# Window zeroing and group placement in the query phase of a hand-scheduled graph layer kernel

A Trainium2 kernel in raw Bass, reviewed for correctness before it was run.

## The reference

~~~python
import numpy as np
import jax
import jax.numpy as jnp
def _softmax(x, axis=-1):
    return jax.nn.softmax(x, axis=axis)
def _gelu(x):
    return jax.nn.gelu(x, approximate=True)
def _silu(x):
    return jax.nn.silu(x)
def _sigmoid(x):
    return jax.nn.sigmoid(x)
def _layernorm(x, axis=-1, eps=1e-05):
    m = jnp.mean(x, axis=axis, keepdims=True)
    v = jnp.var(x, axis=axis, keepdims=True)
    return (x - m) / jnp.sqrt(v + eps)
def _scatter_add(tgt, idx, src, axis=0):
    return tgt.at[idx].add(src)
def _segment_sum(src, seg, n):
    return jax.ops.segment_sum(src, seg, n)
kernel_name = 'mk_gps_d1_gnn_r8_99052b'
def setup_inputs(seed: int=0):
    np.random.seed(seed)
    _w = jnp.asarray
    def _rec_inputs():
        import jax
        import jax.numpy as jnp
        _gk = jax.random.key(seed)
        x = -7.329e-05 + 0.9999 * jax.random.normal(jax.random.fold_in(_gk, 1), (1250, 1024), jnp.float32)
        _s = jax.random.randint(jax.random.fold_in(_gk, 2), (20000,), 0, 1250, jnp.int32)
        _d = jax.random.randint(jax.random.fold_in(_gk, 3), (20000,), 0, 1250, jnp.int32)
        _loop = jnp.arange(1250, dtype=jnp.int32)
        src = jnp.concatenate([_s, _d, _loop])
        dst = jnp.concatenate([_d, _s, _loop])
        _o = jnp.argsort(dst, stable=True)
        src = src[_o]
        dst = dst[_o]
        edge_weight = -0.000130211 + 0.031236 * jax.random.normal(jax.random.fold_in(_gk, 12), (41250,), jnp.float32)
        return (x, src, dst, edge_weight)
    x, src, dst, edge_weight = _rec_inputs()
    def _L0_gnn_setup():
        import jax, jax.numpy as jnp
        import numpy as np
        INDIM = 1024
        OUTDIM = 1024
        NNZ = 8192
        N = 6250
        key = jax.random.key(seed)
        k1, k2, k3, k4, k5 = jax.random.split(key, 5)
        x = jax.random.normal(k1, (N, INDIM), dtype=jnp.float32)
        stdv = np.sqrt(6.0 / (INDIM + OUTDIM))
        nnz_weight = jax.random.uniform(k2, (NNZ,), dtype=jnp.float32, minval=-stdv, maxval=stdv)
        bias = jax.random.normal(k3, (OUTDIM,), dtype=jnp.float32) * 0.02
        row = jax.random.randint(k4, (NNZ,), 0, OUTDIM, dtype=jnp.int64)
        col = jax.random.randint(k5, (NNZ,), 0, INDIM, dtype=jnp.int64)
        edge_index = jnp.stack([row, col])
        return {'x': x, 'nnz_weight': nnz_weight, 'bias': bias, 'edge_index': edge_index}
    _L0_gnn_all = _L0_gnn_setup()
    _L0_gnn_in = {k: v for k, v in _L0_gnn_all.items() if k in ('bias',)}
    del _L0_gnn_all
    def _L0_mix_setup():
        import jax, jax.numpy as jnp
        import numpy as np
        DIM = 1024
        HEADS = 16
        DHEAD = DIM // HEADS
        EPS_NORM = 1e-06
        EPS_DEN = 1e-06
        def rmsnorm(x, w):
            xf = x.astype(jnp.float32)
            return (w * xf * jax.lax.rsqrt(jnp.mean(xf * xf, axis=-1, keepdims=True) + EPS_NORM)).astype(x.dtype)
        key = jax.random.key(seed)
        ks = jax.random.split(key, 6)
        b, n = (4, 512)
        x = jax.random.normal(ks[0], (b, n, DIM), dtype=jnp.float32)
        W_qkv = jax.random.normal(ks[1], (DIM, 3 * DIM), dtype=jnp.float32) * DIM ** (-0.5)
        qn_w = jnp.ones((DIM,), dtype=jnp.float32)
        kn_w = jnp.ones((DIM,), dtype=jnp.float32)
        W_out = jax.random.normal(ks[2], (DIM, DIM), dtype=jnp.float32) * DIM ** (-0.5)
        b_out = jnp.zeros((DIM,), dtype=jnp.float32)
        return {'x': x, 'W_qkv': W_qkv, 'qn_w': qn_w, 'kn_w': kn_w, 'W_out': W_out, 'b_out': b_out}
    _L0_mix_all = _L0_mix_setup()
    _L0_mix_in = {k: v for k, v in _L0_mix_all.items() if k in ('W_qkv', 'qn_w', 'kn_w', 'W_out', 'b_out')}
    del _L0_mix_all
    def _L0_ffn_setup():
        import jax, jax.numpy as jnp
        import numpy as np
        B, S, D = (1, 256, 1024)
        I = 256
        E = 8
        K = 2
        LIMIT = 7.0
        ALPHA = 1.702
        EPS = 1e-05
        def _swiglu(h):
            x_glu = jnp.minimum(h[..., ::2], LIMIT)
            x_lin = jnp.clip(h[..., 1::2], -LIMIT, LIMIT)
            return x_glu * jax.nn.sigmoid(ALPHA * x_glu) * (x_lin + 1.0)
        def _moe(t, gate_w, gate_b, mlp1_w, mlp1_b, mlp2_w, mlp2_b):
            T = t.shape[0]
            logits = t @ gate_w + gate_b
            top_v, top_i = jax.lax.top_k(logits, K)
            probs = jax.nn.softmax(top_v, axis=-1)
            w = jnp.zeros((T, E), t.dtype).at[jnp.arange(T)[:, None], top_i].set(probs)
            def body(acc, ew):
                w1, b1, w2, b2, we = ew
                h = _swiglu(t @ w1 + b1)
                y = h @ w2 + b2
                return (acc + we[:, None] * y, None)
            acc0 = jnp.zeros((T, t.shape[1]), t.dtype)
            acc, _ = jax.lax.scan(body, acc0, (mlp1_w, mlp1_b, mlp2_w, mlp2_b, w.T))
            return acc
        key = jax.random.key(seed)
        ks = jax.random.split(key, 4)
        s = 0.02
        return {'x': jax.random.normal(ks[0], (B, S, D), jnp.float32), 'norm_scale': jnp.ones((D,), jnp.float32), 'gate_w': jax.random.normal(ks[1], (D, E), jnp.float32) * s, 'gate_b': jnp.zeros((E,), jnp.float32), 'mlp1_w': jax.random.normal(ks[2], (E, D, 2 * I), jnp.float32) * s, 'mlp1_b': jnp.zeros((E, 2 * I), jnp.float32), 'mlp2_w': jax.random.normal(ks[3], (E, I, D), jnp.float32) * s, 'mlp2_b': jnp.zeros((E, D), jnp.float32)}
    _L0_ffn_all = _L0_ffn_setup()
    _L0_ffn_in = {k: v for k, v in _L0_ffn_all.items() if k in ('norm_scale', 'gate_w', 'gate_b', 'mlp1_w', 'mlp1_b', 'mlp2_w', 'mlp2_b')}
    del _L0_ffn_all
    return {'x': x, 'src': src, 'dst': dst, 'edge_weight': edge_weight, 'L0_gnn_bias': _L0_gnn_in['bias'], 'L0_mix_W_qkv': _L0_mix_in['W_qkv'], 'L0_mix_qn_w': _L0_mix_in['qn_w'], 'L0_mix_kn_w': _L0_mix_in['kn_w'], 'L0_mix_W_out': _L0_mix_in['W_out'], 'L0_mix_b_out': _L0_mix_in['b_out'], 'L0_ffn_norm_scale': _L0_ffn_in['norm_scale'], 'L0_ffn_gate_w': _L0_ffn_in['gate_w'], 'L0_ffn_gate_b': _L0_ffn_in['gate_b'], 'L0_ffn_mlp1_w': _L0_ffn_in['mlp1_w'], 'L0_ffn_mlp1_b': _L0_ffn_in['mlp1_b'], 'L0_ffn_mlp2_w': _L0_ffn_in['mlp2_w'], 'L0_ffn_mlp2_b': _L0_ffn_in['mlp2_b']}
def reference(x, src, dst, edge_weight, L0_gnn_bias, L0_mix_W_qkv, L0_mix_qn_w, L0_mix_kn_w, L0_mix_W_out, L0_mix_b_out, L0_ffn_norm_scale, L0_ffn_gate_w, L0_ffn_gate_b, L0_ffn_mlp1_w, L0_ffn_mlp1_b, L0_ffn_mlp2_w, L0_ffn_mlp2_b):
    import jax
    import jax.numpy as jnp
    def _L0_gnn_ref(x, nnz_weight, bias, edge_index):
        import jax, jax.numpy as jnp
        import numpy as np
        INDIM = 1024
        OUTDIM = 1024
        NNZ = 8192
        N = 6250
        row, col = (edge_index[0], edge_index[1])
        W = jnp.zeros((OUTDIM, INDIM), dtype=nnz_weight.dtype).at[row, col].add(nnz_weight)
        return x @ W.T + bias
    def _L0_mix_ref(x, W_qkv, qn_w, kn_w, W_out, b_out):
        import jax, jax.numpy as jnp
        import numpy as np
        DIM = 1024
        HEADS = 16
        DHEAD = DIM // HEADS
        EPS_NORM = 1e-06
        EPS_DEN = 1e-06
        def rmsnorm(x, w):
            xf = x.astype(jnp.float32)
            return (w * xf * jax.lax.rsqrt(jnp.mean(xf * xf, axis=-1, keepdims=True) + EPS_NORM)).astype(x.dtype)
        b, n, _ = x.shape
        qkv = x @ W_qkv
        q, k, v = jnp.split(qkv, 3, axis=-1)
        q = rmsnorm(q, qn_w)
        k = rmsnorm(k, kn_w)
        def split_heads(t):
            return t.reshape(b, n, HEADS, DHEAD).transpose(0, 2, 1, 3)
        q, k, v = map(split_heads, (q, k, v))
        q = jax.nn.relu(q).astype(jnp.float32)
        k = jax.nn.relu(k).astype(jnp.float32)
        v = v.astype(jnp.float32)
        kv = jnp.einsum('bhnd,bhne->bhde', k, v)
        out = jnp.einsum('bhnd,bhde->bhne', q, kv)
        k_sum = k.sum(axis=2)
        normalizer = jnp.einsum('bhnd,bhd->bhn', q, k_sum) + EPS_DEN
        out = out / normalizer[..., None]
        out = out.transpose(0, 2, 1, 3).reshape(b, n, DIM)
        return out @ W_out + b_out
    def _L0_ffn_ref(x, norm_scale, gate_w, gate_b, mlp1_w, mlp1_b, mlp2_w, mlp2_b):
        import jax, jax.numpy as jnp
        import numpy as np
        B, S, D = (1, 256, 1024)
        I = 256
        E = 8
        K = 2
        LIMIT = 7.0
        ALPHA = 1.702
        EPS = 1e-05
        def _swiglu(h):
            x_glu = jnp.minimum(h[..., ::2], LIMIT)
            x_lin = jnp.clip(h[..., 1::2], -LIMIT, LIMIT)
            return x_glu * jax.nn.sigmoid(ALPHA * x_glu) * (x_lin + 1.0)
        def _moe(t, gate_w, gate_b, mlp1_w, mlp1_b, mlp2_w, mlp2_b):
            T = t.shape[0]
            logits = t @ gate_w + gate_b
            top_v, top_i = jax.lax.top_k(logits, K)
            probs = jax.nn.softmax(top_v, axis=-1)
            w = jnp.zeros((T, E), t.dtype).at[jnp.arange(T)[:, None], top_i].set(probs)
            def body(acc, ew):
                w1, b1, w2, b2, we = ew
                h = _swiglu(t @ w1 + b1)
                y = h @ w2 + b2
                return (acc + we[:, None] * y, None)
            acc0 = jnp.zeros((T, t.shape[1]), t.dtype)
            acc, _ = jax.lax.scan(body, acc0, (mlp1_w, mlp1_b, mlp2_w, mlp2_b, w.T))
            return acc
        Bx, Sx, Dx = x.shape
        ms = jnp.mean(x * x, axis=-1, keepdims=True)
        t = (x * jax.lax.rsqrt(ms + EPS) * norm_scale).reshape(Bx * Sx, Dx)
        y = _moe(t, gate_w, gate_b, mlp1_w, mlp1_b, mlp2_w, mlp2_b)
        return x + y.reshape(Bx, Sx, Dx)
    edge_index = jnp.stack([src, dst])
    xn = _layernorm(x, axis=-1)
    x = x + _L0_gnn_ref(xn, edge_weight, L0_gnn_bias, edge_index) + _L0_mix_ref(xn[None], L0_mix_W_qkv, L0_mix_qn_w, L0_mix_kn_w, L0_mix_W_out, L0_mix_b_out)[0]
    x = x + _L0_ffn_ref(_layernorm(x, axis=-1)[None], L0_ffn_norm_scale, L0_ffn_gate_w, L0_ffn_gate_b, L0_ffn_mlp1_w, L0_ffn_mlp1_b, L0_ffn_mlp2_w, L0_ffn_mlp2_b)[0]
    return x
_drawn_inputs = setup_inputs
def setup_inputs(seed=0):
    import zlib
    import numpy as np
    out = dict(_drawn_inputs(seed))
    spreads = {'L0_mix_qn_w': (1.0, 0.6),
     'L0_mix_kn_w': (1.0, 0.6),
     'L0_mix_b_out': (0.0, 0.1),
     'L0_ffn_norm_scale': (1.0, 0.546),
     'L0_ffn_gate_b': (0.0, 0.317),
     'L0_ffn_mlp1_b': (0.0, 0.798),
     'L0_ffn_mlp2_b': (0.0, 0.1)}
    factors = {'L0_gnn_bias': 2.721}
    for name, (base, spread) in spreads.items():
        noise = np.random.default_rng([zlib.crc32(name.encode()), seed]).standard_normal(out[name].shape)
        drawn = base * np.exp(spread * noise) if base else spread * noise
        out[name] = jnp.asarray(drawn.astype(out[name].dtype))
    for name, factor in factors.items():
        out[name] = (out[name] * factor).astype(out[name].dtype)
    return out
~~~

## The kernel before

This version passed the check below.

Parts that the change does not touch are left out, as marked.

~~~python
from contextlib import ExitStack
import concourse.bass as bass
from concourse import mybir
F32 = mybir.dt.float32
F16 = mybir.dt.float16
I32 = mybir.dt.int32
U32 = mybir.dt.uint32
ALU = mybir.AluOpType
ACT = mybir.ActivationFunctionType
AX = mybir.AxisListType
ENG = mybir.EngineType
P = 128
N, D = 1250, 1024
TT = 125
NT = N // TT
KT = D // P
HEADS = 16
PAIRS = HEADS // 2
AT_UNITS = PAIRS * NT // 2
E, HID = 8, 256
BIAS = 2 * HID + D
NE = 41250
CHUNKS = -(-NE // P)
LAST_ROWS = CHUNKS - 2 * P
WIN = 16
WINDOWS = D // WIN
G = 8
KV_GROUPS = 4 * (NT - 2)
GROUPS = -(-(CHUNKS + WINDOWS - 1) // G)
STEPS = (GROUPS + 2) * G
Q_GROUPS = GROUPS - KV_GROUPS
assert Q_GROUPS == 17
GRP = [(0, 418), (418, 416), (834, 416)]
GW = 418
AW = 2 * TT
PIECE = 2048
N_PIECE_Q, N_PIECE_O, N_PIECE_E = 4, 4, 3
PIECES = 32
EARLY = 2 * NT + 2
HALF = PIECE // 2
QUARTER = PIECE // 4
QUARTERS = 4 * (PIECES - EARLY)
assert QUARTERS == 4 * NT
BLOCKS = (2 * N + E * (P - 1)) // P
SX = 32.0
SW = 256.0
ST = 16.0
SKV = 256.0
SQ = 128.0
FOLD = SX / (SQ * SKV)
EPS_LN, EPS_Q, EPS_T = 1e-5, 1e-6, 1e-5
XNT_AT = 0
A_AT = 40000
B_AT = A_AT + 65536
C_AT = B_AT + 32768
S_AT = C_AT + 32768
TOP = 212800
def build_gps_layer(nc, x, edges, gnn_bias, w_qkv, qn_w, kn_w, w_flat, b_out,
                    norm_scale, gate_w, gate_b, mlp1_b, mlp2_b, out):
    scratch = lambda name, shape, dt: nc.dram_tensor(name, shape, dt, kind="Internal").ap()
# ... lines 61 to 63 left out
    with ExitStack() as ctx:
        arena = ctx.enter_context(nc.sbuf_tensor("arena", [P, TOP // 4], F32))
        bank = [ctx.enter_context(nc.psum_tensor(f"bank{b}", [P, 512], F32)) for b in range(6)]
        windows = ctx.enter_context(nc.psum_tensor("windows", [P, G * P], F32))
        bank += [windows[:, 0:512], windows[:, 512:1024]]
        sem = lambda name: ctx.enter_context(nc.semaphore(name))
# ... lines 70 to 84 left out
        class Place:
            def __init__(self, at, end):
                self.at, self.end = at, end
            def __call__(self, shape, dt=F32):
# ... lines 89 to 95 left out
        S = Place(S_AT, TOP)
# ... lines 97 to 132 left out
        C = Place(C_AT, S_AT)
# ... lines 134 to 147 left out
        B = Place(B_AT, C_AT)
# ... lines 149 to 160 left out
        T = Place(table_at, TOP)
# ... lines 162 to 172 left out
        Q = Place(stage_at, after_quarter)
# ... lines 174 to 179 left out
        C = Place(C_AT, S_AT)
        bias = C([3 * BIAS])
        T = C
# ... lines 183 to 191 left out
        W = Place(A_AT + 40000, A_AT + 40000 + 8 * D)
# ... lines 193 to 195 left out
        R = Place(24576, A_AT)
# ... lines 197 to 215 left out
        table_mm = sem("table_mm"); table_step = sem("table_step"); table_read = sem("table_read"); table_done = sem("table_done")
        knw_in = sem("knw_in"); qn_in = sem("qn_in"); qn_ready = sem("qn_ready"); acc_zero = sem("acc_zero"); win_zero = sem("win_zero")
        t_whole = sem("t_whole");
        kv_mm = sem("kv_mm"); k_sq = sem("k_sq"); kw_ready = sem("kw_ready"); k_hi = sem("k_hi"); k_lo = sem("k_lo")
        k_ss = sem("k_ss"); k_sd = sem("k_sd"); k_rs = sem("k_rs"); v_hi = sem("v_hi")
        v_lo = sem("v_lo"); kv_used = sem("kv_used")
        hot_ready = sem("hot_ready"); hot_key = sem("hot_key"); step_mm = sem("step_mm"); acc_done = sem("acc_done")
        dve_step = sem("dve_step"); act_step = sem("act_step"); pool_step = sem("pool_step")
        kv_zero = sem("kv_zero"); kvn_ready = sem("kvn_ready"); kvt_psum = sem("kvt_psum"); kvt_hi = sem("kvt_hi"); kvt_ready = sem("kvt_ready")
# ... lines 225 to 255 left out
        START = 1
        class Steps:
# ... lines 258 to 263 left out
            def enter(self, i, per):
                self.start = self.base + self.n if not hasattr(self, "start") else self.start
                self.base, self.n, self.per = self.start + i * per, 0, per
            def leave(self, iters):
# ... lines 268 to 272 left out
        def tok(i, n=TT):
            return bass.ds(i * TT, n)
        x_rows = x.rearrange("(i p) d -> i p d", p=TT)
        t_rows = t_dram.rearrange("(i p) d -> i p d", p=TT)
        base_rows = out[0:N].rearrange("(i p) d -> i p d", p=TT)
        kv_rows = w_qkv.rearrange("(k p) c -> p k c", p=P)
        def wkv_part(l, m):
            q, below = divmod(m, 2)
            return wkv[:, l, 4 * below:4 * below + 4, q * 512:(q + 1) * 512]
        def wide_part(m):
            return wide[m % 4].rearrange("p (k c) -> p k c", k=4)
        HALVES_OF = [0, 4] + [5] * (NT - 2)
        assert sum(HALVES_OF) == 2 * EARLY
        def halves(i):
            a = sum(HALVES_OF[0:i])
            return list(range(a, a + HALVES_OF[i]))
        def half_rows(ref, n):
            return ref[n // 2, :, n % 2 * HALF:(n % 2 + 1) * HALF]
        def xt_bank(i, half):
            return {(0, 0): 1, (0, 1): 2, (1, 1): 3}.get((i, half), 0)
        Q_AT = {}
        for u in range(11):
            if u in (1, 3, 5, 7, 9, 10):
                Q_AT[u, "mid"] = KV_GROUPS + len(Q_AT)
            Q_AT[u, "end"] = KV_GROUPS + len(Q_AT)
        assert len(Q_AT) == Q_GROUPS
        FIRST_SPLIT = 11
        FIRST_RANKS = NT - 3
        def splits(unit):
            return range(max(3 * (unit - FIRST_SPLIT), 0), min(3 * (unit - FIRST_SPLIT) + 3, KT))
        def tile_dma(eng, to, frm, s):
            for a, b in ((0, 112), (112, TT)):
                eng.dma_start(to[a:b], frm[a:b]).then_inc(s, 16)
        def row_of(rows3, i):
            return rows3[bass.ds(i, 1)].rearrange("o p d -> (o p) d")
        def folds(u):
            return range(8 * u // 3, 8 * (u + 1) // 3)
        QUARTERS_OF = {2: 6, 3: 5, 4: 5, 5: 5, 6: 5, 7: 5, 8: 5, 9: 4}
        first_quarter = {i: sum(QUARTERS_OF[m] for m in range(2, i)) for i in QUARTERS_OF}
        assert sum(QUARTERS_OF.values()) == QUARTERS
        def quarters(i, a=0, b=None):
            n = QUARTERS_OF[i]
            return range(first_quarter[i] + a, first_quarter[i] + (n if b is None else min(b, n)))
        def fold_bank(n):
            return (3, 4, 6)[n % 3]
        def unit_bank(unit):
            return (5, 7)[unit % 2] if unit < 4 else 2 + unit % 2
        SQUARES = (7, 2, 4)
        block = ctx.enter_context(nc.Block())
        @block.sync
        def _(sp):
# ... lines 324 to 327 left out
            def load_wkv(m):
                q, below = divmod(m, 2)
                if m >= 4:
                    sp.wait_ge(wkv_lo, m - 3)
# ... lines 332 to 346 left out
            def ask(n):
                if n < 2:
                    sp.wait_ge(wkv_lo, 8)
                else:
                    sp.wait_ge(piece_done, n - 1)
                sp.dma_start(stage[n % 2], half_rows(w_flat, n)).then_inc(stage_in[n % 2], 16)
# ... lines 353 to 486 left out
        def _(pool):
# ... lines 488 to 497 left out
            pool.iota(step_iota, [[1, STEPS]], base=0, channel_multiplier=0,
                      allow_small_or_imprecise_dtypes=True).then_inc(consts, 1)
            pool.iota(col_iota, [[1, P], [0, 2]], base=0, channel_multiplier=0,
                      allow_small_or_imprecise_dtypes=True).then_inc(consts, 1)
            pool.memset(zeros, 0.0).then_inc(consts, 1)
            for tile_, v in ((eps_x, EPS_LN / (SX * SX)), (eps_k, EPS_Q * 65536.0), (eps_den, 64e-12 * EPS_Q),
                             (eps_b, EPS_LN), (eps_t, EPS_T / (ST * ST))):
# ... lines 505 to 515 left out
            for a in (0, 64):
                pool.memset(head_mask[a:a + 64, a:a + 64], 1.0).then_inc(kv_zero, 1)
            def attend_lo(j, g, unit):
                pool.wait_ge(at_hi, unit + 1)
                pool.tensor_tensor(ut16[:, j, bass.ds(2 * g + 1, 1), :].rearrange("p o n -> p (o n)"), att[j % 2],
                                   ut16[:, j, bass.ds(2 * g, 1), :].rearrange("p o n -> p (o n)"), ALU.subtract).then_inc(at_done, 1)
# ... lines 522 to 550 left out
            pool.wait_ge(m_mm, 2 * KT)
            pool.iota(e_iota, [[0, NT], [1, E]], base=0, channel_multiplier=0, allow_small_or_imprecise_dtypes=True).then_inc(rank_iota, 1)
            pool.iota(place_iota, [[1, P]], base=0, channel_multiplier=0, allow_small_or_imprecise_dtypes=True).then_inc(rank_iota, 1)
            mix_out(NT - 3, 1)
            mix_out(NT - 2, 0)
# ... lines 556 to 558 left out
            for tile_, pattern, mult in ((b_iota, [[1, BLOCKS]], 0), (token_f, [[TT, NT]], 1), (spare_row, [[1, 1]], 1)):
                pool.iota(tile_, pattern, base=1 if tile_ is token_f else N + 1 if tile_ is spare_row else 0, channel_multiplier=mult,
                          allow_small_or_imprecise_dtypes=True).then_inc(route_iota, 1)
            for e in range(E - 1):
                for c, at in enumerate(([o // 2 for o in slot_off], [0, BIAS, 2 * BIAS])):
# ... lines 564 to 572 left out
            def add_block(b, s):
                pool.tensor_copy(to_idx[s], to_of[:, bass.ds(b, 1)]).then_inc(to_ready, 1)
                pool.wait_ge(to_ready, b + 1)
                pool.wait_ge(y_scaled, b + 1)
                if not (isinstance(b, int) and b == 0):
                    pool.wait_ge(y_added, 16 * b)
                apart(pool)
# ... lines 580 to 604 left out
        def _(pe):
# ... lines 606 to 609 left out
            def first_counts():
                pe.wait_ge(table_step, 1)
                for r in range(3):
                    for q in range(r):
                        pe.matmul(bank[7][:, r:r + 1], ones[0:rows_of[q], :], n_win[0:rows_of[q], q:q + 1], start=(q == 0), stop=False)
                    mm = pe.matmul(bank[7][:, r:r + 1], upper[0:rows_of[r], :], n_win[0:rows_of[r], r:r + 1], start=(r == 0), stop=True)
                mm.then_inc(table_mm, 1)
            def table_column(c, b):
                terms = ((dst8, src_hi), (lo_c,), (ew_hi, ew_lo), (None,))[c]
                for r in range(3):
                    n = rows_of[r]
                    for term in terms:
                        lhs, rhs = (ones16[0:n, :], win_pick) if c == 3 else (term[0:n, r, :], pick)
                        mm = pe.matmul(bank[b][:, 0:STEPS], lhs, rhs[0:n, r, :], start=(r == 0 and term is terms[0]), stop=(r == 2 and term is terms[-1]))
                mm.then_inc(table_mm, 1)
            def xt_half(i, half):
# ... lines 626 to 629 left out
            def kv_unit(i, b, c0, lower=None):
                for k in range(KT):
                    if k == KT // 2 and lower is not None:
                        pe.wait_ge(wkv_lo, lower)
                        if lower == 2:
                            pe.wait_ge(xt_done, 2)
                    for n, (l, r) in enumerate(((0, 0), (0, 1), (1, 0))):
                        mm = pe.matmul(bank[b][0:TT, :], xt[:, l, k, tok(i)], wkv[:, r, k, c0:c0 + 512],
                                       start=(k == 0 and n == 0), stop=(k == KT - 1 and n == 2))
                mm.then_inc(kv_mm, 1)
            def kv_sums():
                for p in range(PAIRS):
                    for l, r in ((0, 0), (0, 1), (1, 0)):
                        mm = pe.matmul(bank[3 + p // 3][:, (p % 3) * 130:(p % 3) * 130 + 129], kt_[l][0:TT, p * P:(p + 1) * P],
                                       vt_[r][0:TT, p, 0:129], start=False, stop=False, skip_group_check=True)
                mm.then_inc(kv_used, 1)
            def step_slots(n):
                _, slot = nc.values_load_multi_w_load_instructions(
                    slot_at[0:1, bass.ds(n * G, G)], engines=(ENG.PE,), min_val=0, max_val=(G - 1) * P,
                    skip_runtime_bounds_check_because="the windows of a group are consecutive")
                return slot
            def steps(n, zero_with=None, slot=None):
                h = n % 2
                if slot is None:
                    slot = step_slots(n)
                pe.wait_ge(hot_ready, n + 1)
                if zero_with is None:
                    pe.wait_ge(win_zero, n + 1)
                else:
                    pe.wait_ge(acc_done, START + n)
                    for half in range(2):
                        pe.matmul(bank[6 + half], zeros, zero_with, start=True, stop=False, skip_group_check=True)
                for j in range(G):
                    lo, key_hi, key_lo = (one_hot[h][:, m, :].rearrange("p (a k j) -> p a k j", a=G // 2, j=2)[:, j // 2, :, j % 2] for m in range(3))
                    o = windows[:, bass.ds(slot[j], P)]
                    pe.matmul(o, key_hi, lo, start=False, stop=False, skip_group_check=True)
                    mm = pe.matmul(o, key_lo, lo, start=False, stop=False, skip_group_check=True)
                mm.then_inc(step_mm, 1)
            pe.wait_ge(xn_first, 1)
            xt_half(0, 0)
            xt_half(0, 1)
            pe.wait_ge(xt_done, 1)
            pe.wait_ge(wkv_lo, 1)
            kv_unit(0, 0, 0, lower=2)
            pe.wait_ge(wkv_lo, 3)
            kv_unit(0, 1, 512, lower=4)
            pe.wait_ge(wkv_lo, 5)
            kv_unit(0, 2, 1024, lower=6)
            pe.wait_ge(xn_ready, 1)
            pe.wait_ge(kw_ready, 1)
            xt_half(1, 0)
            xt_half(1, 1)
            pe.wait_ge(wkv_lo, 7)
# ... lines 683 to 687 left out
            for b in range(3):
                pe.matmul(bank[3 + b][:, :], zeros, any_kv, start=True, stop=False, skip_group_check=True)
            pe.wait_ge(v_lo, 2)
            kv_sums()
# ... lines 692 to 707 left out
            for i in range(2, NT):
# ... lines 709 to 711 left out
                if i == 2:
                    pe.wait_ge(table_done, 1)
                slot = step_slots(n)
                pe.wait_ge(v_lo, 2 * i)
                kv_sums()
                steps(n, slot=slot)
                kv_unit(i, 1, 512)
                steps(n + 1)
                if i + 1 < NT:
                    pe.wait_ge(xn_ready, i + 1)
                    pe.wait_ge(kw_ready, 2 * i + 1)
                    xt_half(i + 1, 0)
                kv_unit(i, 2, 1024)
                steps(n + 2)
                if i + 1 < NT:
                    pe.wait_ge(xt_done, 2 * i + 3)
                    xt_half(i + 1, 1)
                pe.wait_ge(kw_ready, 2 * i + 2)
                kv_unit(i, 1, 1536)
                steps(n + 3)
            def kv_turn():
                pe.wait_ge(kvn_ready, 1)
                for p in range(PAIRS):
                    mm = pe.transpose(bank[3 + p // 4][:, (p % 4) * P:(p % 4 + 1) * P], kvn[:, p, :], ident)
                mm.then_inc(kvt_psum, 1)
            def wo_fold(n):
                k, half = divmod(n, 2)
                if n == 0:
                    pe.wait_ge(kvt_ready, 1)
                    for hl in range(2):
                        pe.wait_ge(wo_in[hl], 16 * N_PIECE_O)
                if n >= 3:
                    pe.wait_ge(m_done, n - 2)
                for c, (l, r) in enumerate(((0, 0), (0, 1), (1, 0))):
                    mm = pe.matmul(bank[fold_bank(n)][:, :], kvt[:, l, k * P:(k + 1) * P], wo[:, r, k, half * 512:half * 512 + 512], start=(c == 0), stop=(c == 2))
                mm.then_inc(m_mm, 1)
            def sums_of_squares(g):
                pe.wait_ge(q_split, START + 3 * (KT - 1) + g + 1)
                pe.matmul(bank[SQUARES[g]][:, 0:GRP[g][1]], ones, qss[:, g, 0:GRP[g][1]], start=True, stop=True).then_inc(eps_mm, 1)
            def attend_unit(j, g, unit, early=False):
                if early:
                    pe.wait_ge(eps_ready, 1)
                if unit >= 2:
                    pe.wait_ge(at_f, START + unit - 1)
                pe.matmul(bank[unit_bank(unit)][:, 0:AW], head_mask, ut[:, j, g * AW:(g + 1) * AW], start=True, stop=True).then_inc(at_mm, 1)
            any_x = xt[:, 0, 0, 0:512]
            def q_units(t, first=False, last=False):
                for u in range(6):
                    h, g = divmod(u, 3)
                    a, n = GRP[g]
                    if g == 0:
                        pe.wait_ge(wq_in[h], 32 * (t + 1))
                    pe.wait_ge(q_evac, START + 6 * t + (max(u - 2, 0) if isinstance(t, int) and t == 0 else u - 2))
                    for k in range(KT):
                        if k == KT // 2 and (6 * t + u, "mid") in Q_AT:
                            steps(Q_AT[6 * t + u, "mid"], any_x)
                        if last and u >= 4 and k == KT // 2:
                            attend_unit(2 * u - 8, 0, 2 * u - 8, early=True)
                        for c, (l, r) in enumerate(((0, 0), (1, 0), (0, 1))):
                            mm = pe.matmul(bank[u % 3][:, 0:n], wq[h][:, l, k, :], xt[:, r, k, a:a + n],
                                           start=(k == 0 and c == 0), stop=(k == KT - 1 and c == 2))
                    mm.then_inc(q_mm, 1)
                    if first and u == 0:
                        pe.wait_ge(v_lo, 2 * NT)
                        kv_sums()
                    if (6 * t + u, "end") in Q_AT:
                        steps(Q_AT[6 * t + u, "end"], any_x)
                    if first and u == 2:
                        kv_turn()
                    if last:
                        for f in folds(u):
                            wo_fold(f)
                        if u == 3:
                            sums_of_squares(0)
                        if u >= 4:
                            attend_unit(2 * u - 7, 0, 2 * u - 7, early=True)
            q_units(0, first=True)
            q_units(1)
            q_units(2)
            q_units(3, last=True)
            def graph_part(i, o, half, a, b):
                c0 = half * 512
                for k in range(a, b):
                    for c, (l, r) in enumerate(((0, 0), (0, 1), (1, 0))):
                        pe.matmul(o[half][0:TT, :], xt[:, l, k, tok(i)], wg[:, r, k, c0:c0 + 512], start=(k == 0 and c == 0), stop=False)
            def attend_part(t, h, o, half, a, b):
                c0 = half * 512
                for k in range(a, b):
                    for c, (l, r) in enumerate(((0, 0), (0, 1), (1, 0))):
                        mm = pe.matmul(o[half][0:TT, :], ut16[:, k, bass.ds(2 * t + l, 1), h * TT:(h + 1) * TT].rearrange("p o n -> p (o n)"),
                                       wo[:, r, k, c0:c0 + 512], start=False, stop=(k == KT - 1 and c == 2))
                if b == KT:
                    mm.then_inc(mix_mm, 1)
            pe.wait_ge(acc_done, START + GROUPS)
            pe.wait_ge(wg_in[0], 32)
            pe.wait_ge(q_evac, START + 3 * KT - 1)
# ... lines 808 to 823 left out
            for i, half in ((0, 0), (0, 1), (1, 0), (1, 1)):
                attend_unit(4 + 2 * i + half, 1, PAIRS + 4 + 2 * i + half)
                attend_part(0, i, (bank[0:2], bank[6:8])[i], half, 0, 8)
            def mix_tile(i, h, t, attend=True):
                for half in range(2):
                    pe.wait_ge(x1_half, 2 * i - 1 + half)
# ... lines 830 to 839 left out
            def gate_tile(i, h):
                pe.wait_ge(t_ready, i + 1)
                if not (isinstance(i, int) and i == 0):
                    pe.wait_ge(tt_done, 2 * i)
                for k in range(KT):
# ... lines 845 to 852 left out
            def ranks(a, b):
                o, flat = bank[2][0:TT, a * E:b * E], lambda v: v[0:TT, a:b].rearrange("p a b -> p (a b)")
                pe.matmul(o, upper[0:TT, 0:TT], flat(both), start=True, stop=False)
                return pe.matmul(o, ones[0:TT, 0:TT], flat(run), start=False, stop=True)
            gate_tile(0, 0)
            pe.wait_ge(mixc_in, 80)
# ... lines 859 to 867 left out
            pe.wait_ge(route_mm, 2)
            pe.matmul(bank[1][:, 0:E], ones[0:TT, :], run[0:TT, NT, :], start=True, stop=True).then_inc(rank_mm, 1)
            ranks(FIRST_RANKS, NT).then_inc(rank_mm, 1)
            pe.wait_ge(slots_ready, 1)
# ... lines 872 to 875 left out
            for u in range(2 * NT):
                for c in range(2):
                    mm = pe.matmul(bank[1][:, 0:BLOCKS], place_hot[0:TT, u, :], block_p[0:TT, c, u, :], start=(u == 0 and c == 0), stop=(u == 2 * NT - 1 and c == 1))
            mm.then_inc(prob_mm, 1)
            def row_T(b, s, q):
# ... lines 881 to 899 left out
            def down(b):
# ... lines 901 to 903 left out
                for half in range(2):
                    for k in range(2):
                        for c, (l, r) in enumerate(((0, 0), (0, 1), (1, 0))):
                            mm = pe.matmul(bank[half][:, :], actT[:, l, k, :], arena16[:, bass.ds(off + 8192 + r * 2048 + k * D + half * 512, 512)],
                                           start=(k == 0 and c == 0), stop=(k == 1 and c == 2))
                mm.then_inc(y_mm, 1)
            def expert_block(b, s, q, first=False, last=False):
                off = pe.value_load(blk_i[0:1, bass.ds(b, 1)], min_val=0, max_val=TOP // 2 - 12288)
                need = pe.value_load(exp_i[0:1, bass.ds(b, 1)], min_val=0, max_val=E)
# ... lines 913 to 922 left out
            row_T(0, 0, 0)
            expert_block(0, 0, 0, first=True)
            with pe.Fori(0, (BLOCKS - 3) // 4) as t:
                for h in range(4):
                    expert_block(4 * t + h + 1, (h + 1) % 4, t + (h + 1) // 4)
            expert_block(BLOCKS - 2, (BLOCKS - 2) % 4, (BLOCKS - 2) // 4)
            expert_block(BLOCKS - 1, (BLOCKS - 1) % 4, (BLOCKS - 1) // 4, last=True)
            act_T(BLOCKS - 1)
            down(BLOCKS - 1)
        @block.scalar
        def _(act_e):
# ... lines 934 to 939 left out
            def xt_hi_half(i, half):
                a_.wait_ge(xt_psum, 2 * i + half + 1)
                a_.activation(xt[:, 0, 4 * half:4 * half + 4, tok(i)], bank[xt_bank(i, half)][:, 0:4 * TT].rearrange("p (k n) -> p k n", n=TT), ACT.Copy).then_inc(xt_hi, 1)
            def first_sqrt():
                a_.wait_ge(stat_ready, 1)
# ... lines 945 to 995 left out
            for m in (1, 2, 3):
                wkv_part_hi(m)
            row_norm(1)
            wkv_part_hi(4)
            k_square(0, 0)
            wkv_part_hi(5)
            k_relu(0, 0)
            wkv_part_hi(6)
            k_square(0, 1)
            wkv_part_hi(7)
            for half in range(2):
                xt_hi_half(1, half)
            k_relu(0, 1)
            k_root(0)
            a_.wait_ge(k_rs, 1)
            for c in range(2):
                v_half(0, c)
            row_sums(2)
            row_root(2)
            row_norm(2)
            def zero_windows(n):
                if n < KV_GROUPS:
                    a_.wait_ge(acc_done, START + n)
                    a_.activation(windows[:, :].rearrange("p (a b) -> p a b", b=P), zeros.unsqueeze(1).to_broadcast([P, G, P]), ACT.Copy).then_inc(win_zero, 1)
            hs = halves(1)
            k_square(1, 0)
            k_relu(1, 0)
            row_sums(3)
            for n in hs[0:2]:
                piece_hi(n)
            a_.wait_ge(row_sq, 6)
            k_square(1, 1)
            k_relu(1, 1)
            k_root(1)
            xt_hi_half(2, 0)
            row_root(3)
            a_.wait_ge(k_rs, 2)
            v_half(1, 0)
            for n in hs[2:4]:
                piece_hi(n)
            xt_hi_half(2, 1)
            row_norm(3)
            a_.wait_ge(table_done, 1)
            zero_windows(0)
            v_half(1, 1)
            piece_hi(halves(2)[0])
            for i in range(2, NT):
# ... lines 1043 to 1047 left out
                piece_hi(hs[1])
                zero_windows(4 * (i - 2) + 1)
                if i + 2 < NT:
                    a_.wait_ge(row_sq, 2 * (i + 2))
# ... lines 1052 to 1056 left out
                if i + 1 < NT:
                    xt_hi_half(i + 1, 0)
                zero_windows(4 * (i - 2) + 2)
                piece_hi(hs[2])
                if i + 2 < NT:
# ... lines 1062 to 1065 left out
                if i + 1 < NT:
                    xt_hi_half(i + 1, 1)
                zero_windows(4 * (i - 2) + 3)
                piece_hi(hs[4])
                v_half(i, 1)
                zero_windows(4 * (i - 2) + 4)
                if i + 1 < NT:
                    piece_hi(halves(i + 1)[0])
# ... lines 1074 to 1077 left out
            def fold_hi(n):
                k, half = divmod(n, 2)
                a_.wait_ge(m_mm, n + 1)
                a_.activation(wo[:, 0, k, half * 512:half * 512 + 512], bank[fold_bank(n)][:, :], ACT.Copy, scale=FOLD).then_inc(m_hi, 1)
            a_.wait_ge(qk_ready, 1)
            def acc_part_hi(k):
                a_.activation(acc_hi_part[:, k, :], w_acc[:, k * D:(k + 1) * D], ACT.Copy).then_inc(acc_hi, 1)
            def eps_part(g):
                if g == 0:
                    a_.wait_ge(acc_out, 16 * 2 * KT)
                a_.wait_ge(eps_mm, g + 1)
                a_.activation(eps_row[:, GRP[g][0]:sum(GRP[g])], bank[SQUARES[g]][:, 0:GRP[g][1]], ACT.Sqrt, bias=eps_den, scale=64e-12 / D).then_inc(eps_ready, 1)
            def attend_hi(j, g, unit):
                a_.wait_ge(at_f, START + unit + 1)
                a_.activation(ut16[:, j, 2 * g, :], att[j % 2], ACT.Copy).then_inc(at_hi, 1)
            def q_turn(t, first=False, last=False):
                for u in range(6):
                    h, g = divmod(u, 3)
                    a, n = GRP[g]
                    if last and u >= 4:
                        attend_hi(2 * u - 8, 0, 2 * u - 8)
                    a_.wait_ge(q_mm, 6 * t + u + 1)
                    a_.wait_ge(q_split, START + max(6 * t + u - 1, 0))
                    a_.activation(usq[u % 2][:, 0:n], bank[u % 3][:, 0:n], ACT.Square, scale=1.0 / (SX * SW)).then_inc(q_sq, 1)
                    a_.activation(ut[:, 2 * t + h, a:a + n], bank[u % 3][:, 0:n], ACT.Relu, scale=ks_sum[:, 2 * t + h:2 * t + h + 1]).then_inc(q_evac, 1)
                    if first and u == 3:
                        kvt_copy()
                    if last:
                        for m in folds(u):
                            fold_hi(m)
                        if u == 3:
                            eps_part(0)
                        if u >= 4:
                            attend_hi(2 * u - 7, 0, 2 * u - 7)
                    for k in splits(6 * t + u):
                        if k == 0:
                            a_.wait_ge(acc_done, START + GROUPS)
                        acc_part_hi(k)
            q_turn(0, first=True)
            q_turn(1)
            q_turn(2)
            q_turn(3, last=True)
            for g in (1, 2):
                eps_part(g)
# ... lines 1122 to 1144 left out
            for i in range(2, NT - 2):
                t, h = divmod(i, 2)
                qs = list(quarters(i))
                attend_hi(4 * h, t + 1, PAIRS * (t + 1) + 4 * h)
# ... lines 1149 to 1163 left out
            a_.activation(pe_[0:TT], pe_[0:TT], ACT.Exp).then_inc(pexp_in, 1)
            def row_hi(b, s, first=False):
                a_.wait_ge(rt_psum, b + 1)
                if not first:
# ... lines 1168 to 1178 left out
            def scale_y(b, s):
                a_.wait_ge(y_ready, START + b + 1)
                a_.activation(ysb[s], ysb[s], ACT.Copy, scale=p_of[:, bass.ds(b, 1)]).then_inc(y_scaled, 1)
            row_hi(0, 0, first=True)
            row_hi(1, 1, first=True)
            sigmoid(0)
            row_hi(2, 0)
# ... lines 1186 to 1201 left out
        def _(v):
            st = Steps(v, dve_step)
            for s in (at_f, gate_done, y_ready, acc_done, q_split):
                v.sem_inc(s, START)
            v.wait_ge(consts, 11)
# ... lines 1207 to 1273 left out
            def xt_lo_half(i, half):
                v.wait_ge(xt_hi, 2 * i + half + 1)
                v.tensor_tensor(xt[:, 1, 4 * half:4 * half + 4, tok(i)], bank[xt_bank(i, half)][:, 0:4 * TT].rearrange("p (k n) -> p k n", n=TT),
                                xt[:, 0, 4 * half:4 * half + 4, tok(i)], ALU.subtract).then_inc(xt_done, 1)
            def wkv_part_lo(m):
                v.wait_ge(wkv_hi, m + 1)
# ... lines 1280 to 1292 left out
            def accumulate(n):
# ... lines 1294 to 1297 left out
                v.wait_ge(step_mm, n + 1)
                v.wait_ge(acc_done, START + n)
                v.tensor_tensor(w_acc[:, bass.ds(at[0], G * P)], windows[:, :], w_acc[:, bass.ds(at[0], G * P)], ALU.add).then_inc(acc_done, 1)
            def accumulate_make(n):
                accumulate(n)
                if n + 2 < GROUPS:
# ... lines 1304 to 1434 left out
            def fold_lo(n):
                k, half = divmod(n, 2)
                c = slice(half * 512, half * 512 + 512)
                v.wait_ge(m_hi, n + 1)
                v.scalar_tensor_tensor(wo[:, 1, k, c], bank[fold_bank(n)][:, :], FOLD, wo[:, 0, k, c], ALU.mult, ALU.subtract).then_inc(m_done, 1)
            def acc_part_lo(k):
                v.wait_ge(acc_hi, k + 1)
                v.tensor_tensor(acc_lo_part[k], w_acc[:, k * D:(k + 1) * D], acc_hi_part[:, k, :], ALU.subtract).then_inc(acc_lo, 1)
            def q_unit(t, u):
                g = u % 3
                n = GRP[g][1]
                v.wait_ge(q_sq, 6 * t + u + 1)
                v.wait_ge(q_split, START + 6 * t + u)
                v.tensor_tensor(qss[:, g, 0:n], qss[:, g, 0:n], usq[u % 2][:, 0:n], ALU.add).then_inc(q_split, 1)
            def attend_unit(j, g, unit):
                o, a = bank[unit_bank(unit)], att[j % 2]
                cols = slice(g * AW, (g + 1) * AW)
                if unit == 0:
                    v.wait_ge(eps_ready, 1)
                v.wait_ge(at_mm, unit + 1)
                if unit >= 2:
                    v.wait_ge(at_done, START + unit - 1)
                st.done(v.tensor_tensor(a, o[:, 0:AW], eps_row[:, cols], ALU.add))
                st.done(v.reciprocal(a, a))
                v.scalar_tensor_tensor(a, ut[:, j, cols], SQ, a, ALU.mult, ALU.mult).then_inc(at_f, 1)
            def q_turn(t, first=False, last=False):
                for u in range(6):
                    for at in ("mid", "end"):
                        if (6 * t + u, at) in Q_AT:
                            accumulate_make(Q_AT[6 * t + u, at])
                    if last and u >= 4:
                        attend_unit(2 * u - 8, 0, 2 * u - 8)
                    q_unit(t, u)
                    if first and u == 3:
                        kvt_lo()
                    for k in splits(6 * t + u):
                        acc_part_lo(k)
                    if last:
                        for f in folds(u):
                            fold_lo(f)
                        if u >= 4:
                            attend_unit(2 * u - 7, 0, 2 * u - 7)
            key_sums()
            q_turn(0, first=True)
            q_turn(1)
            q_turn(2)
            q_turn(3, last=True)
            v.wait_ge(eps_ready, 3)
            for j in range(4, PAIRS):
                attend_unit(j, 0, j)
            def add_half(i, h, half):
                c = slice(half * 512, half * 512 + 512)
                o = bank[6 + half] if i == 1 else bank[half]
                v.wait_ge(xb_ready, i + 1)
                v.wait_ge(mix_mm, 2 * i + half + 1)
# ... lines 1490 to 1528 left out
            def places(a, b):
# ... lines 1530 to 1541 left out
                for c in range(2):
                    ins = v.tensor_tensor(place_hot[0:TT, c * NT + a:c * NT + b], place_iota[0:TT].unsqueeze(1).to_broadcast([TT, b - a, P]),
                                          slot_pf[0:TT, 0, c, a:b].unsqueeze(2).to_broadcast([TT, b - a, P]), ALU.is_equal)
                return ins
            def quarter_split(q):
                v.wait_ge(quarter_hi, q + 1)
# ... lines 1548 to 1559 left out
            for i in range(2, NT - 2):
                t, h = divmod(i, 2)
                unit = PAIRS * (t + 1) + 4 * h
                qs = list(quarters(i))
                attend_unit(4 * h, t + 1, unit)
                mix_norm(i - 1, (i - 1) // 2, 1 - h)
                if i > 2:
                    gate(i - 3)
                    top_two(i - 3, i - 2)
                quarter_split(qs[0])
                attend_unit(4 * h + 1, t + 1, unit + 1)
                quarter_split(qs[1])
                attend_unit(4 * h + 2, t + 1, unit + 2)
                add_half(i, h, 0)
                quarter_split(qs[2])
# ... lines 1575 to 1712 left out
_OUT = (N + P, D)
def kernel(**inputs):
# ... lines 1715 to 1743 left out
    args = {k: nc.dram_tensor(f"in_{k}", v.shape, mybir.dt.from_np(v.dtype), kind="ExternalInput").ap() for k, v in arrays.items()}
    out = nc.dram_tensor("out_x", _OUT, F32, kind="ExternalOutput").ap()
# ... lines 1746 to 1749 left out
~~~

## The change

The graph groups that run during the query projection are spread evenly over the K steps of units 0 to 10, instead of sitting at the middle and end of units. The TensorEngine no longer clears the `windows` banks with two zero matmuls per group. The ScalarEngine clears them in this phase too, through the existing `zero_windows` and `win_zero`, so the PE stream keeps only useful matmuls.

~~~diff
--- before.py
+++ after.py
@@ -290,13 +290,13 @@
             return ref[n // 2, :, n % 2 * HALF:(n % 2 + 1) * HALF]
         def xt_bank(i, half):
             return {(0, 0): 1, (0, 1): 2, (1, 1): 3}.get((i, half), 0)
         Q_AT = {}
-        for u in range(11):
-            if u in (1, 3, 5, 7, 9, 10):
-                Q_AT[u, "mid"] = KV_GROUPS + len(Q_AT)
-            Q_AT[u, "end"] = KV_GROUPS + len(Q_AT)
+        for n in range(Q_GROUPS):
+            Q_AT[divmod((n + 1) * 11 * KT // Q_GROUPS - 1, KT)] = KV_GROUPS + n
         assert len(Q_AT) == Q_GROUPS
+        def q_groups(unit):
+            return [Q_AT[unit, k] for k in range(KT) if (unit, k) in Q_AT]
         FIRST_SPLIT = 11
         FIRST_RANKS = NT - 3
         def splits(unit):
             return range(max(3 * (unit - FIRST_SPLIT), 0), min(3 * (unit - FIRST_SPLIT) + 3, KT))
@@ -647,19 +647,14 @@
                 _, slot = nc.values_load_multi_w_load_instructions(
                     slot_at[0:1, bass.ds(n * G, G)], engines=(ENG.PE,), min_val=0, max_val=(G - 1) * P,
                     skip_runtime_bounds_check_because="the windows of a group are consecutive")
                 return slot
-            def steps(n, zero_with=None, slot=None):
+            def steps(n, slot=None):
                 h = n % 2
                 if slot is None:
                     slot = step_slots(n)
                 pe.wait_ge(hot_ready, n + 1)
-                if zero_with is None:
-                    pe.wait_ge(win_zero, n + 1)
-                else:
-                    pe.wait_ge(acc_done, START + n)
-                    for half in range(2):
-                        pe.matmul(bank[6 + half], zeros, zero_with, start=True, stop=False, skip_group_check=True)
+                pe.wait_ge(win_zero, n + 1)
                 for j in range(G):
                     lo, key_hi, key_lo = (one_hot[h][:, m, :].rearrange("p (a k j) -> p a k j", a=G // 2, j=2)[:, j // 2, :, j % 2] for m in range(3))
                     o = windows[:, bass.ds(slot[j], P)]
                     pe.matmul(o, key_hi, lo, start=False, stop=False, skip_group_check=True)
@@ -753,19 +748,18 @@
                     pe.wait_ge(eps_ready, 1)
                 if unit >= 2:
                     pe.wait_ge(at_f, START + unit - 1)
                 pe.matmul(bank[unit_bank(unit)][:, 0:AW], head_mask, ut[:, j, g * AW:(g + 1) * AW], start=True, stop=True).then_inc(at_mm, 1)
-            any_x = xt[:, 0, 0, 0:512]
             def q_units(t, first=False, last=False):
                 for u in range(6):
                     h, g = divmod(u, 3)
                     a, n = GRP[g]
                     if g == 0:
                         pe.wait_ge(wq_in[h], 32 * (t + 1))
                     pe.wait_ge(q_evac, START + 6 * t + (max(u - 2, 0) if isinstance(t, int) and t == 0 else u - 2))
                     for k in range(KT):
-                        if k == KT // 2 and (6 * t + u, "mid") in Q_AT:
-                            steps(Q_AT[6 * t + u, "mid"], any_x)
+                        if k > 0 and (6 * t + u, k - 1) in Q_AT:
+                            steps(Q_AT[6 * t + u, k - 1])
                         if last and u >= 4 and k == KT // 2:
                             attend_unit(2 * u - 8, 0, 2 * u - 8, early=True)
                         for c, (l, r) in enumerate(((0, 0), (1, 0), (0, 1))):
                             mm = pe.matmul(bank[u % 3][:, 0:n], wq[h][:, l, k, :], xt[:, r, k, a:a + n],
@@ -773,10 +767,10 @@
                     mm.then_inc(q_mm, 1)
                     if first and u == 0:
                         pe.wait_ge(v_lo, 2 * NT)
                         kv_sums()
-                    if (6 * t + u, "end") in Q_AT:
-                        steps(Q_AT[6 * t + u, "end"], any_x)
+                    if (6 * t + u, KT - 1) in Q_AT:
+                        steps(Q_AT[6 * t + u, KT - 1])
                     if first and u == 2:
                         kv_turn()
                     if last:
                         for f in folds(u):
@@ -1013,9 +1007,9 @@
             row_sums(2)
             row_root(2)
             row_norm(2)
             def zero_windows(n):
-                if n < KV_GROUPS:
+                if n < GROUPS:
                     a_.wait_ge(acc_done, START + n)
                     a_.activation(windows[:, :].rearrange("p (a b) -> p a b", b=P), zeros.unsqueeze(1).to_broadcast([P, G, P]), ACT.Copy).then_inc(win_zero, 1)
             hs = halves(1)
             k_square(1, 0)
@@ -1095,8 +1089,10 @@
                     h, g = divmod(u, 3)
                     a, n = GRP[g]
                     if last and u >= 4:
                         attend_hi(2 * u - 8, 0, 2 * u - 8)
+                    for n in q_groups(6 * t + u):
+                        zero_windows(n + 1)
                     a_.wait_ge(q_mm, 6 * t + u + 1)
                     a_.wait_ge(q_split, START + max(6 * t + u - 1, 0))
                     a_.activation(usq[u % 2][:, 0:n], bank[u % 3][:, 0:n], ACT.Square, scale=1.0 / (SX * SW)).then_inc(q_sq, 1)
                     a_.activation(ut[:, 2 * t + h, a:a + n], bank[u % 3][:, 0:n], ACT.Relu, scale=ks_sum[:, 2 * t + h:2 * t + h + 1]).then_inc(q_evac, 1)
@@ -1458,11 +1454,10 @@
                 st.done(v.reciprocal(a, a))
                 v.scalar_tensor_tensor(a, ut[:, j, cols], SQ, a, ALU.mult, ALU.mult).then_inc(at_f, 1)
             def q_turn(t, first=False, last=False):
                 for u in range(6):
-                    for at in ("mid", "end"):
-                        if (6 * t + u, at) in Q_AT:
-                            accumulate_make(Q_AT[6 * t + u, at])
+                    for n in q_groups(6 * t + u):
+                        accumulate_make(n)
                     if last and u >= 4:
                         attend_unit(2 * u - 8, 0, 2 * u - 8)
                     q_unit(t, u)
                     if first and u == 3:
~~~

## The check

The check is the build for the chip, then a run in the instruction-level simulator with its race detector on. The run must end, and the outputs must be finite and agree with the reference within bounds. The ways it can end:

A. it passes
B. a data race: two accesses to the same memory (SBUF, PSUM or DRAM) that nothing orders, a PSUM bank conflict among them
C. a semaphore race: a wait that different increments can meet, or an increment or clear that is not ordered with a wait and can change what the wait sees
D. deadlock or hang: instructions wait on each other for ever, whether the build finds the cycle, the simulator stops, or the run times out
E. NaN or inf turns up in an output or on the way
F. wrong values: finite, but they differ from the reference by more than the check allows
G. a read of memory that was never written or still holds another tile's data, or an access out of bounds
H. the build refuses the kernel: no space, an operand or instruction that the hardware rules do not allow, or a check of the builder such as low-precision accumulation
I. the chip stops the program with an error

## The review, before the run

**Group placement (safe).** `divmod((n + 1) * 11 * KT // Q_GROUPS - 1, KT)` gives (0,4), (1,1), (1,6), (2,3), (3,0), (3,6), (4,3), (5,0), (5,5), (6,2), (6,7), (7,5), (8,2), (8,7), (9,4), (10,1), (10,7). That is 17 distinct keys in ascending order. PE runs a key with k < 7 before step k + 1 and a key with k = 7 after the unit, so each runs once. Every unit from 0 to 10 has at least one group.

**`win_zero` counts (safe).** The KV loop's last call is `zero_windows(4 * (i - 2) + 4)` with i = 9, which is group 32. The new bound `n < GROUPS` now emits it. The query phase emits 33 to 48, and the call for 49 is dropped. This makes 49 increments against a last wait of `win_zero >= 49`.

**Window banks (safe).** DVE's `accumulate(n)` raises `acc_done` and ACT zeroes after `acc_done >= START + n + 1`. PE then waits `win_zero`, and DVE waits `step_mm`, so no two engines share a window bank unordered. The Trainium skill's PSUM page says engine writes leave the written bits alone and that zero is a safe seed either way. The KV phase already relied on this.

**Deadlock (probably safe).**
- In unit 1, PE `steps(33)` needs zero(33), which needs accumulate(32), which needs `steps(32)` in unit 0.
- `steps(34)` needs zero(34), which needs accumulate(33).
- ACT reaches zero(33) before unit 0's evacuation and zero(34) after it, and PE's `q_evac` wait for the next bank lags enough.
- `steps(32)` now precedes the last `kv_sums()`. It needs only accumulate(31), which should precede `key_sums()`, although that loop is partly hidden.

**ACT `q_turn`: least trusted, and it breaks.** The unit starts with `a, n = GRP[g]`, so n is 418 or 416. The new loop `for n in q_groups(6 * t + u): zero_windows(n + 1)` rebinds the same local. Both activations below still use it: `usq[u % 2][:, 0:n]` and `ut[:, 2 * t + h, a:a + n]`.

Unit 0 therefore evacuates 32 columns, unit 1 evacuates 34 and unit 10 evacuates 48. Units 11 to 23 have no group and keep the right width. PE still writes the full bank and the semaphores still count, so nothing stalls. Slices on both sides shrink together, so the build has no shape to refuse. DVE's loop also uses `n`, but `q_unit` takes its own width from `GRP`. PE passes the group straight to `steps`.

**What the readers then see.** DVE adds all 418 or 416 columns of `usq` into `qss`. PE and DVE read every column of `ut`. For pairs 0 to 2, and two of the three groups of pair 3, most columns of `ut` were never written as query values.

`W = Place(A_AT + 40000, ...)` and the 40000-byte size of `ut` suggest that it lies at `A_AT`, over the dead `wkv` fp16 halves. If so, the bytes read as fp32 are signed numbers spread over many binades, without the ReLU.

The denominator from `head_mask` is then a signed sum of 64 such numbers and sometimes nearly cancels. `attend_unit` computes `ut * SQ / denominator`, and ACT copies it to fp16 in `ut16`. A ratio above about 512 gives 128 × 512 = 65536, past the fp16 maximum of 65504.

There are roughly 8000 bad denominators, each with about one chance in a thousand, so several infinities are likely. `attend_lo` then subtracts infinity, and the mix matmul adds opposite infinities into NaN.

If `usq` lies on bytes never written, DVE's read of it is outcome G, even earlier. If its stale bytes sum negative, the `Sqrt` in `eps_part` makes NaN. If none of this happens, the attention rows are still finite garbage far outside the bounds.

**Races.** The stale `wkv` bytes were written by ACT and DVE before PE's `wkv_lo` waits, so reading them should be ordered.

Chances: A 2%, B 4%, C 1%, D 3%, E 50%, F 29%, G 8%, H 2%, I 1%.

Forecast: E.

## The result

The version produced NaN or inf.

~~~text
NonfiniteError: arena has 3 nonfinite elements, 0.009375%
~~~

## The repair

A later version passed the same check. Against the failing version:

~~~diff
--- before.py
+++ after.py
@@ -1084,20 +1084,20 @@
             def attend_hi(j, g, unit):
                 a_.wait_ge(at_f, START + unit + 1)
                 a_.activation(ut16[:, j, 2 * g, :], att[j % 2], ACT.Copy).then_inc(at_hi, 1)
             def q_turn(t, first=False, last=False):
                 for u in range(6):
                     h, g = divmod(u, 3)
                     a, n = GRP[g]
                     if last and u >= 4:
                         attend_hi(2 * u - 8, 0, 2 * u - 8)
-                    for n in q_groups(6 * t + u):
-                        zero_windows(n + 1)
+                    for group in q_groups(6 * t + u):
+                        zero_windows(group + 1)
                     a_.wait_ge(q_mm, 6 * t + u + 1)
                     a_.wait_ge(q_split, START + max(6 * t + u - 1, 0))
                     a_.activation(usq[u % 2][:, 0:n], bank[u % 3][:, 0:n], ACT.Square, scale=1.0 / (SX * SW)).then_inc(q_sq, 1)
                     a_.activation(ut[:, 2 * t + h, a:a + n], bank[u % 3][:, 0:n], ACT.Relu, scale=ks_sum[:, 2 * t + h:2 * t + h + 1]).then_inc(q_evac, 1)
                     if first and u == 3:
                         kvt_copy()
                     if last:
                         for m in folds(u):
                             fold_hi(m)
@@ -1449,20 +1449,20 @@
                     v.wait_ge(eps_ready, 1)
                 v.wait_ge(at_mm, unit + 1)
                 if unit >= 2:
                     v.wait_ge(at_done, START + unit - 1)
                 st.done(v.tensor_tensor(a, o[:, 0:AW], eps_row[:, cols], ALU.add))
                 st.done(v.reciprocal(a, a))
                 v.scalar_tensor_tensor(a, ut[:, j, cols], SQ, a, ALU.mult, ALU.mult).then_inc(at_f, 1)
             def q_turn(t, first=False, last=False):
                 for u in range(6):
-                    for n in q_groups(6 * t + u):
-                        accumulate_make(n)
+                    for group in q_groups(6 * t + u):
+                        accumulate_make(group)
                     if last and u >= 4:
                         attend_unit(2 * u - 8, 0, 2 * u - 8)
                     q_unit(t, u)
                     if first and u == 3:
                         kvt_lo()
                     for k in splits(6 * t + u):
                         acc_part_lo(k)
                     if last:
                         for f in folds(u):
~~~

## Which parts matter

Each of these was run through the same check:

- only the part of the repair at lines 1093 to 1094 (from `for n in q_groups(6 * t + u):`) of the failing version: passed the check
- only the part of the repair at lines 1458 to 1459 (from `for n in q_groups(6 * t + u):`) of the failing version: produced NaN or inf, as before

## Why

**The fault.** In ACT's `q_turn` every unit starts with `a, n = GRP[g]`, so `n` is the column width, 418 or 416. The change then adds, in the same function:

`for n in q_groups(6 * t + u):`
`    zero_windows(n + 1)`

A Python `for` loop rebinds the name in its function and leaves it at the last item. After the loop `n` is a group number, yet two activations still use it as a width: the Square into `usq[u % 2][:, 0:n]` from `bank[u % 3][:, 0:n]`, and the Relu into `ut[:, 2 * t + h, a:a + n]`.

**The numbers.** `KV_GROUPS` is 32. `Q_AT` gives unit 0 group 32, unit 1 groups 33 and 34, and so on up to unit 10 with groups 47 and 48. Every unit from 0 to 10 has at least one group, so these units evacuate only 32 to 48 columns. Units 11 to 23 have none and keep the right width. Pairs 0, 1 and 2 lose most of their columns, and so do the first two of pair 3's three column groups.

Nothing stops this earlier. Input and output shrink together, so the shapes agree. `q_sq` and `q_evac` still rise once per unit, so no wait is left open.

**How it reaches the message.** The readers keep the full width. PE's `attend_unit` multiplies `head_mask` by `ut[:, j, g * AW:(g + 1) * AW]`, which is 250 columns. DVE adds `eps_row`, takes the reciprocal and multiplies by `ut` and `SQ`. ACT's `attend_hi` copies the result to `ut16`. For pair 0 and `g` = 0, only columns 0 to 31 of those 250 were evacuated.

The message gives 3 elements as 0.009375%, so the percentage is taken over 32000 elements. The whole `arena` has 128 × 53200, so this must be a part of it, most likely the operand of one instruction. That is 128 × 250, the size of an `att` tile and of one `attend_hi` output. The denominator comes from a matmul and is shared by all partitions of a head. A non-finite `ut` entry, a zero denominator or a NaN in `eps_row` would therefore spoil at least 64 elements of a column of `att`. If the count is of a result, three elements point to an elementwise overflow after the reciprocal. The likely one is the fp16 copy, where a nearly cancelling denominator gives a quotient above 65504.

This last step is inference. The message names no instruction, other shapes also have 32000 elements, a count taken on the 250 stale columns of `ut` as an operand would fit as well, and the lines that place `ut` and `usq` are left out. What the stale bytes held is not shown.

**The repair.** Renaming the loop variable to `group` in ACT's `q_turn` leaves `n` at the `GRP` width for both activations. That part alone passed. It is a cure: the full columns are written again, and the comparison with the reference passes.

The same rename in DVE's `q_turn` has nothing to do with the fault. There `n` is used only inside its loop, and `q_unit` takes its own `n = GRP[g][1]`. That part alone failed as before.

The rest of the change stays in the passing version: the new `Q_AT` placement, the wider bound `if n < GROUPS`, and the removal of PE's zero matmuls. None of it is at fault.

## On a chip

Yes: the narrow widths are fixed in the emitted instructions, so on a chip ACT would also leave most of `ut` and `usq` unwritten for units 0 to 10, and attention would be computed from stale bytes. This rests on the code; whether infinities or only wrong finite values came out would depend on what those bytes held, and no chip run is shown.

## The review in hindsight

The forecast of E was right, and so was the cause. The deciding step was to follow one name through the function: "The new loop `for n in q_groups(6 * t + u): zero_windows(n + 1)` rebinds the same local." The review then put numbers on it, 32, 34 and 48 columns, and explained why neither the build nor a wait would notice. It also cleared DVE's similar loop because `q_unit` reads `GRP` itself; the runs of the two parts confirm this.

The choice of E over F was less certain, since it rested on where `ut` lies, which is in lines left out, and the review marked it as a supposition. The route it favoured, a near-cancelling denominator followed by an fp16 overflow, fits three bad elements out of 32000. Its other route, NaN through the `Sqrt`, would have struck whole columns, and the count speaks against it.

## What to carry to other kernels

When a change inserts a loop into the body of an emitting function, check whether its variable already names a width or offset that later lines in that function still use. Slices that shrink on both sides can pass the shape checks and leave the semaphore counts intact, as here, so compare the width written with the width its readers take. In a nonfinite message, divide the count by the percentage to get the number of elements checked, which may be one access and not the whole named tensor, and ask whether so few elements could have come through a matmul.
